# A change to a kernel

A Trainium2 kernel in raw Bass. Each change is traced through the code before it is run; then its result is given, and at the end why.

## The kernel

This version passes the check below. Parts that the changes do not touch are left out, as marked.

~~~python
import concourse.bass as bass
from concourse import mybir
from contextlib import ExitStack
P = 128
CG = 4
UG = 4
UC = CG * UG
RING = 4
NSLOT = RING * UC
W = 48
XR = 4
BT = 7
EARLY = 6
LN_EPS = 1e-5
RANGE_EPS = 1e-8
def build(nc, x, src, dst, etype, weight, W1, root1, b1, W2, root2, b2, W3, b3, out):
    fp32, bf16, i32 = mybir.dt.float32, mybir.dt.bfloat16, mybir.dt.int32
    ALU, ACT, AX = mybir.AluOpType, mybir.ActivationFunctionType, mybir.AxisListType.X
    REDUCE_MAX = bass.bass_isa.ReduceOp.max
    N, D = x.shape
    E = src.shape[0]
    R = W1.shape[0]
    RD = R * D
    NT = -(-N // P)
    last_rows = N - (NT - 1) * P
    ACC = max(NT * P, N + W)
    C = -(-E // P)
    tail_edges = E - (C - 1) * P
    NG = -(-C // CG)
    NU = -(-NG // UG)
    NI = -(-NU // RING)
    last_units = NU - (NI - 1) * RING
    last_chunks = C - (NU - 1) * UC
    CT = -(-C // P)
    MB = -(-CT // 4)
    RW = R * W
    NB = NT // BT
    RAW = RING * UG
    WIN = max(2 * UC * RW, 4 * CT * P)
    full = (CT - 1) * P
    rest = C - full - 1
    LIST_LOADS = (CT > 1) + (rest > 0) + 1 + (tail_edges < P)
# ... lines 43 to 45 left out
    table0 = nc.dram_tensor("table0", (N, D), fp32, kind="Internal").ap()
    table1 = nc.dram_tensor("table1", (NT * P, RD), fp32, kind="Internal").ap()
    table2 = nc.dram_tensor("table2", (NT * P, 2 * D), fp32, kind="Internal").ap()
    gathered = (table0, table1.rearrange("n (r d) -> (n r) d", d=D), table2.rearrange("n (a d) -> (n a) d", d=D))
    ctx = ExitStack()
    with ctx:
        def sb(name, shape, dt=fp32):
            return ctx.enter_context(nc.sbuf_tensor(name, shape, dt))
        def sem(name):
            return ctx.enter_context(nc.semaphore(name))
# ... lines 56 to 71 left out
        x_rows = sb("x_rows", [P, XR, D])
        h_rows = sb("h_rows", [P, XR, D])
        hT = sb("hT", [P, 2, P])
        tile_T = sb("tile_T", [P, 2, P])
        st = sb("st", [P, 2, RD])
        gagg = st[:, 0, :]
        first_f = st[:, 1, 0:P]
        W1s, W2s = sb("W1s", [P, R, D]), sb("W2s", [P, R, D])
        W3s, W3T = sb("W3s", [P, D]), sb("W3T", [P, D])
        root1s, root2s = sb("root1s", [P, D]), sb("root2s", [P, D])
        b1s, b2s = sb("b1s", [P, 1]), sb("b2s", [P, 1])
        b3z, b3row = sb("b3z", [P, D]), sb("b3row", [P, D])
        ident = sb("ident", [P, P])
        zeros = sb("zeros", [P, P])
# ... lines 86 to 92 left out
        extm, extb = sb("extm", [5, 1]), sb("extb", [5, P])
        wscale = sb("wscale", [P, 1])
        small = sb("small", [1, 4])
        flag = sb("flag", [1, 1], i32)
        gtmp = sb("gtmp", [P, 6])
        bank = [ctx.enter_context(nc.psum_tensor(f"bank{k}", [P, 512], fp32)) for k in range(8)]
        list_ps, first_ps, base_ps, w3_ps, ext_ps, extg_ps = bank[4:8], bank[3], bank[4], bank[5], bank[6], bank[7]
        half_ps, mix_ps, wide_ps, own0_ps, turn_ps = bank[0:4], bank[4], bank[5], bank[6], bank[7]
        own_ps = turn_ps[:, P:2 * P]
        agg_ps, fin_ps = bank[0:4], bank[4:6]
        HC = UC // 2
        iota_ps = bank[6][:, 0:W]
        match_ps = bank[6][:, 64:64 + HC * W].rearrange("p (c w) -> p c w", w=W)
        s_first, s_first_f, s_first_t = sem("s_first"), sem("s_first_f"), sem("s_first_t")
        s_list = [sem(f"s_list{k}") for k in range(4)]
        s_weights = sem("s_weights")
        s_const, s_const_d = sem("s_const"), sem("s_const_d")
        s_cast_a, s_cast_d = sem("s_cast_a"), sem("s_cast_d")
        s_turned = sem("s_turned")
# ... lines 112 to 121 left out
        s_agg, s_acc = sem("s_agg"), sem("s_acc")
        s_stats, s_mv, s_std, s_rstd, s_shift, s_norm, s_tab = (
            sem(n) for n in ("s_stats", "s_mv", "s_std", "s_rstd", "s_shift", "s_norm", "s_tab"))
        s_wide, s_half, s_sums, s_mix = (sem(n) for n in ("s_wide", "s_half", "s_sums", "s_mix"))
        s_hturn, s_hT, s_own0, s_own0_add = (sem(n) for n in ("s_hturn", "s_hT", "s_own0", "s_own0_add"))
        s_prep, s_fin, s_fin_a, s_fin_d = (sem(n) for n in ("s_prep", "s_fin", "s_fin_a", "s_fin_d"))
        s_own, s_own_sb, s_zero = sem("s_own"), sem("s_own_sb"), sem("s_zero")
# ... lines 129 to 131 left out
        s_stored = [sem("s_stored0"), sem("s_stored1")]
        s_gidx, s_grow = sem("s_gidx"), sem("s_grow")
        s_gs, s_gwindow, s_gagg, s_gagg_sb, s_gmix, s_gacc = (
            sem(n) for n in ("s_gs", "s_gwindow", "s_gagg", "s_gagg_sb", "s_gmix", "s_gacc"))
        def wait(eng, s, v):
            if isinstance(v, int) and v <= 0:
                return
            eng.wait_ge(s, v)
        def hold(eng, at=None):
            if not isinstance(at, int):
                eng.sem_inc(s_hold)
        def first(b, n):
            return isinstance(b, int) and b < n
        def units(unit, first_unit=0):
            for u in range(first_unit, NU):
                unit(u // RING, u % RING)
        def fours(eng, tile):
            for v in range(XR):
                tile(v, v, 0)
            with eng.Fori(1, NT // XR) as i:
                for v in range(XR):
                    tile(i * XR + v, v, i)
            for v in range(NT % XR):
                tile(NT // XR * XR + v, v, NT // XR)
        def groups_of(u):
            return range(UG) if not isinstance(u, int) else range(min(UG, NG - u * UG))
        def chunks_of(u):
            return UC if not isinstance(u, int) else min(UC, C - u * UC)
        def group_chunks(u, q):
            return CG if not isinstance(u, int) else min(CG, C - (u * UG + q) * CG)
        def columns(t, n=1):
            return acc[:, bass.ds(t * P, n * P)]
        def row_base(r, slot):
            v, k = divmod(slot, UC)
            last = v < last_units - 1 or (v == last_units - 1 and k < last_chunks)
            return 16 * r * (NI - 1 + last)
        def pairs_of(s):
            return len(range(s, NT // 2, 2))
        def stored_by(r, s, n):
            return 16 * ((0, NT // 2, NT // 2 + pairs_of(s))[r] + n)
        def loaded_by(t, n):
            return 16 * (n + 1 + (isinstance(t, int) and t >= NT - 2))
        def x_loads(s):
            return 16 * (pairs_of(s) + ((NT // 2 - 1) % 2 == s))
        def block(b):
            return acc[:, b * BT * P:(b + 1) * BT * P].rearrange("p (t d) -> p t d", d=D)
        def block_parts(b):
            if b < NB - 1:
                return [(0, BT, P)]
            return [(0, BT - 1, P), (BT - 1, BT, last_rows)]
        ZB = EARLY - 1
        TABLED = [16 * sum(len(block_parts(b)) for b in bs) for bs in (range(ZB), range(ZB, NB))]
        def x_blocks(b):
            return 16 * len(block_parts(b))
        program = ctx.enter_context(nc.Block())
        @program.sync
        def _(eng):
            first_edges = src[0:P * P].rearrange("(p e) -> p e", e=P)
            eng.dma_start(first_f.bitcast(i32), first_edges).then_inc(s_first, 16)
            def load_block(b):
                for lo, hi, n in block_parts(b):
                    eng.dma_start(block(b)[0:n, lo:hi, :],
                                  x[(b * BT + lo) * P:(b * BT + hi - 1) * P + n, :].rearrange("(t p) d -> p t d", p=n)
                                  ).then_inc(s_x[b], 16)
# ... lines 196 to 211 left out
            def tile_rows(t):
                return last_rows if t == NT - 1 else P
            def load_pair(to, fr, t, signal):
                s = t % XR
                if t < NT - 2:
                    eng.dma_start(to[:, s:s + 2, :], fr[t * P:(t + 2) * P, :].rearrange("(a p) d -> p a d", p=P)
                                  ).then_inc(signal[s // 2], 16)
                else:
                    for k in range(2):
                        n = tile_rows(t + k)
                        eng.dma_start(to[0:n, s + k, :], fr[(t + k) * P:(t + k) * P + n, :]).then_inc(signal[s // 2], 16)
# ... lines 223 to 249 left out
            for t in range(0, NT, 2):
                s = t // 2 % 2
                eng.wait_ge(s_fin_a, t + (NT + 2))
                eng.wait_ge(s_fin_d, t + 2)
                eng.dma_start(table2[t * P:(t + 2) * P, :].rearrange("(a p) d -> p a d", p=P),
                              st[:, s, :].rearrange("p (a d) -> p a d", a=2)).then_inc(s_stored[s], 16)
            def load_x2(t):
                s = t % XR
                eng.dma_start(x_rows[:, s:s + 2, :], table2[t * P:(t + 2) * P, D:2 * D].rearrange("(a p) d -> p a d", p=P)
                              ).then_inc(s_load[s // 2], 16)
            for s in range(2):
                eng.wait_ge(s_stored[s], stored_by(2, s, 0))
            eng.wait_ge(s_own, NT)
            for t in range(0, XR, 2):
                load_x2(t)
            for t in range(0, NT, 2):
                s = t // 2 % 2
                if t < NT - 2:
                    eng.wait_ge(s_fin_d, t + (NT + 2))
                    eng.dma_start(out[t * P:(t + 2) * P, :].rearrange("(a p) d -> p a d", p=P),
                                  st[:, s, 0:2 * D].rearrange("p (a d) -> p a d", a=2)).then_inc(s_stored[s], 16)
                else:
                    for k in range(2):
                        n = tile_rows(t + k)
                        eng.wait_ge(s_fin_d, t + k + (NT + 1))
                        eng.dma_start(out[(t + k) * P:(t + k) * P + n, :], st[0:n, s, k * D:(k + 1) * D]).then_inc(s_stored[s], 16)
                if t + XR < NT:
                    load_x2(t + XR)
            for s in range(2):
                eng.wait_ge(s_stored[s], stored_by(2, s, x_loads(s) // 16))
        @program.gpsimd
        def _(eng):
            eng.memset(ident[:, :], 0.0).then_inc(s_const, 1)
            eng.wait_ge(s_const, 1)
            eng.affine_select(out=ident[:, :], in_=ident[:, :], compare_op=ALU.not_equal, fill=1.0,
                              base=0, pattern=[[-1, P]], channel_multiplier=1).then_inc(s_const, 1)
            eng.iota(iota[:, :], [[1, RD]], base=0, channel_multiplier=0,
                     allow_small_or_imprecise_dtypes=True).then_inc(s_const, 1)
            eng.iota(first_node[:, :], [[P, NU], [0, UG]], base=0, channel_multiplier=0,
                     allow_small_or_imprecise_dtypes=True).then_inc(s_const, 1)
            def gather(table, slot, signal):
                eng.indirect_dma_start(
                    out=rows[:, slot, :], out_offset=None, in_=table[:, :],
                    in_offset=bass.IndirectOffsetOnAxis(ap=idx[:, slot:slot + 1], axis=0)).then_inc(signal, 16)
            def gather_unit(table, r, i, v):
                u = i * RING + v
                eng.wait_ge(s_idx, u + (r * NU + 1))
                for k in range(chunks_of(u)):
                    gather(table, v * UC + k, s_row[v * UC + k])
            for v in range(RING):
                gather_unit(x, 0, 0, v)
            eng.wait_ge(s_flag, 1)
            narrow = eng.value_load(flag[0:1, 0:1], min_val=0, max_val=1)
            def table_ready(r):
                if r == 0:
                    for k in range(2):
                        eng.wait_ge(s_tabled[k], TABLED[k])
                else:
                    for s in range(2):
                        eng.wait_ge(s_stored[s], stored_by(r, s, 0))
            def fast(r):
                table_ready(r)
                units(lambda i, v: gather_unit(gathered[r], r, i, v), first_unit=0 if r else RING)
            def general(r):
                table_ready(r)
                with eng.Fori(0, C) as c:
                    eng.wait_ge(s_gidx, c + (r * C + 1))
                    hold(eng)
                    gather(gathered[r], 0, s_grow)
# ... lines 319 to 328 left out
        def _(eng):
            def root_of_var(e, p, n):
                eng.wait_ge(s_mv, e + 1)
                eng.activation(std[:, p, 0:n], mv[:, p, 0:n, 1], ACT.Sqrt, bias=eps[:, 0:1]).then_inc(s_std, 1)
            def normalise(out_rows, in_rows, p, k):
                n = out_rows.shape[0]
                return eng.activation(out_rows, in_rows, ACT.Relu, bias=shift[0:n, p, k:k + 1], scale=rstd[0:n, p, k:k + 1])
            def table_rows(b):
                if b + 1 < NB:
                    root_of_var(b + 1, (b + 1) % 2, BT)
                eng.wait_ge(s_shift, b + 1)
                for lo, hi, n in block_parts(b):
                    for t in range(lo, hi):
                        a = block(b)[0:n, t, :]
                        ins = normalise(a, a, b % 2, t)
                ins.then_inc(s_tab, 1)
            eng.wait_ge(s_const_d, N_CONST_D)
            root_of_var(0, 0, BT)
            for b in range(EARLY - 1):
                table_rows(b)
            for a in (0, 2):
                eng.wait_ge(s_list[a], 16 * LIST_LOADS)
                eng.activation(lists[a][:, 0:full], lists[a][:, 0:full].bitcast(i32), ACT.Copy)
                part = lists[a][0:C - full, full:full + P]
                eng.activation(part, part.bitcast(i32), ACT.Copy).then_inc(s_cast_a, 1)
            def copy_lists(a):
                for t in range(MB):
                    n = a * MB + t
                    w = min(512, C - t * 512)
                    eng.wait_ge(s_turned, n + 1)
                    eng.activation((type_col if a == 0 else w_col)[:, t * 512:t * 512 + w], list_ps[n % 4][:, 0:w],
                                   ACT.Copy).then_inc(s_copied_a, 1)
            copy_lists(0)
            copy_lists(3)
            eng.wait_ge(s_tabled[0], TABLED[0])
            eng.memzero(acc[:, 0:ZB * BT * P]).then_inc(s_zero, 1)
            for b in range(EARLY - 1, NB):
                table_rows(b)
# ... lines 367 to 369 left out
            def own_turned(t, s):
                eng.wait_ge(s_hturn, t + 1)
                wait(eng, s_own0, t - 1)
                eng.activation(hT[:, s, :], turn_ps[:, 0:P], ACT.Copy).then_inc(s_hT, 1)
            def prep(r, t, s):
                wait(eng, s_fin, t + (r * NT - 1))
                hold(eng, t)
                if r == 0:
                    eng.activation(tile_T[:, s, :], columns(t), ACT.Relu, bias=b1s[:, 0:1]).then_inc(s_prep, 1)
                else:
                    eng.activation(tile_T[:, s, :], columns(t), ACT.Copy).then_inc(s_prep, 1)
            def finish0(t, s, n):
                eng.wait_ge(s_fin, t + 1)
                wait(eng, s_stored[s], n * 16)
                eng.activation(st[:, s, :], wide_ps[:, :], ACT.Copy).then_inc(s_fin_a, 1)
                eng.wait_ge(s_own, t + 1)
                hold(eng, t)
                eng.activation(columns(t), own_ps, ACT.Identity, bias=b2s[:, 0:1]).then_inc(s_own_sb, 1)
            def finish1(t, v, n, events):
                s = v % 2
                root_of_var(t + events, s, 1)
                eng.wait_ge(s_shift, t + (events + 1))
                eng.wait_ge(s_stored[v // 2], n * 16 + stored_by(1, 0, 0))
                normalise(st[:, v // 2, s * 2 * D:s * 2 * D + D], fin_ps[s][:, 0:D], s, 0).then_inc(s_fin_a, 1)
            def first_round():
                def sums_out(u, v, h, w):
                    eng.wait_ge(s_half, u * 2 + (h + 1))
                    wait(eng, s_mix, u - 1)
                    eng.activation(sums[:, v % 2, 2 * h:2 * h + w, :].rearrange("p g w -> p (g w)"),
                                   half_ps[v % 2 * 2 + h][:, 0:w * RW], ACT.Copy).then_inc(s_sums, 1)
                def unit(i, v):
                    u = i * RING + v
                    for q in range(UG):
                        n = group_chunks(u, q) if first(u, RING) else 0
                        g, p = u * UG + q, q % 2
                        if n:
                            root_of_var(NB + g, p, n)
                        if q == 0 and not first(u, 3):
                            finish0(u - 3, (v - 3) % 2, i * 2 + (v - 3) // 2)
                        if q < 2 and not first(u, 1):
                            sums_out(u - 1, v - 1, q, 2)
                        if q == 2:
                            own_turned(u, v % 2)
                        if n:
                            eng.wait_ge(s_shift, NB + g + 1)
                            for k in range(n):
                                slot = rows[:, v * UC + q * CG + k, :]
                                ins = normalise(slot, slot, p, k)
                            ins.then_inc(s_norm, 1)
                        if q == UG - 1 and not first(u, 2):
                            eng.wait_ge(s_acc, u * UG)
                            eng.wait_ge(s_own0_add, u - 1)
                            prep(0, u - 2, v % 2)
                units(unit)
                sums_out(NU - 1, NU - 1, 0, 2)
                sums_out(NU - 1, NU - 1, 1, NG - (NU - 1) * UG - 2)
                finish0(NT - 3, (NT - 3) % 2, (NT - 3) // 2)
                eng.wait_ge(s_acc, NG)
                eng.wait_ge(s_own0_add, NT)
                prep(0, NT - 2, (NT - 2) % 2)
                prep(0, NT - 1, (NT - 1) % 2)
                for t in range(NT - 2, NT):
                    finish0(t, t % 2, t // 2)
            def fast(r):
                def unit(i, v):
                    u = i * RING + v
                    if r == 1 and not first(u, 2):
                        finish1(u - 2, (u - 2) % XR, (u - 2) // XR, NB + RAW)
                    if not first(u, 1):
                        eng.wait_ge(s_acc, u * UG + (r * NG + UG) if not isinstance(u, int) else r * NG + min(u * UG + UG, NG))
                        prep(r, u - 1, (v - 1) % 2)
                units(unit)
                prep(r, NT - 1, (NT - 1) % 2)
                if r == 1:
                    for t in range(NT - 2, NT):
                        finish1(t, t % XR, t // XR, NB + RAW)
            def general(r):
                if r == 0:
                    with eng.Fori(0, C) as c:
                        with eng.Fori(0, NT) as v:
                            event = c * NT + v + 1
                            eng.wait_ge(s_gagg, event)
                            eng.activation(gagg, agg_ps[0][:, :], ACT.Copy).then_inc(s_gagg_sb, 1)
                eng.wait_ge(s_gacc, (r + 1) * C * NT)
                def tile(t, v, i):
                    s = v % 2
                    if r == 0:
                        own_turned(t, s)
                        eng.wait_ge(s_own0_add, t + 1)
                    prep(r, t, s)
                    if r == 0:
                        finish0(t, s, i * 2 + v // 2)
                    elif r == 1:
                        finish1(t, v, i, NB)
                fours(eng, tile)
# ... lines 465 to 472 left out
        def _(eng):
            eng.wait_ge(s_const, 2)
            eng.wait_ge(s_first_f, 1)
            eng.transpose(first_ps[:, 0:P], first_f, ident[:, :]).then_inc(s_first_t, 1)
            def copied(n):
                a, t = divmod(n, MB)
                return (s_copied_a, t + 1 + (MB if a == 3 else 0)) if a in (0, 3) else (s_copied_d, (a - 1) * MB + t + 1)
            cast = ((s_cast_a, 1), (s_cast_d, 1), (s_cast_a, 2), (s_list[3], 16 * LIST_LOADS))
            for n in range(4 * MB):
# ... lines 482 to 486 left out
                for t in range(4 * t4, min(4 * t4 + 4, CT)):
                    k = min(P, C - t * P)
                    ins = eng.transpose(list_ps[n % 4][:, (t % 4) * P:(t % 4) * P + k], lists[a][0:k, t * P:(t + 1) * P],
                                        ident[0:k, 0:k])
                ins.then_inc(s_turned, 1)
            eng.wait_ge(s_const_d, N_CONST_D)
            eng.wait_ge(*copied(4 * MB - 4))
            eng.wait_ge(s_copied_d, 2 * MB)
            eng.matmul(base_ps[:, 0:NG], row0[:, :], key_col[:, 0:C:CG], start=True, stop=True).then_inc(s_base, 1)
            eng.wait_ge(*copied(4 * MB - 3))
            eng.wait_ge(s_weights, 16 * N_WEIGHTS)
            eng.transpose(w3_ps[:, 0:P], W3s[:, :], ident[:, :])
            eng.matmul(w3_ps[:, P:P + D], row0[:, :], b3z[:, :], start=True, stop=True).then_inc(s_w3, 1)
            eng.wait_ge(s_copied_a, 2 * MB)
            eng.wait_ge(s_ext, 1)
            eng.transpose(ext_ps[0:5, 0:P], ext[:, :], ident[:, :]).then_inc(s_ext_t, 1)
            eng.wait_ge(s_ext_b, 1)
            eng.matmul(extg_ps[:, 0:5], extb[:, :], ident[0:5, 0:5], start=True, stop=True).then_inc(s_ext_t, 1)
            eng.wait_ge(s_base_c, 1)
            eng.wait_ge(s_w3c, 1)
            eng.wait_ge(s_flag, 1)
            narrow = eng.value_load(flag[0:1, 0:1], min_val=0, max_val=1)
            def mix(rhs, w):
                for k in range(R):
                    ins = eng.matmul(mix_ps[:, 0:w], W1s[:, k, :], rhs(k), start=(k == 0), stop=(k == R - 1))
                return ins
            def own_turn(i, t, slot):
                eng.wait_ge(s_hload[slot // 2], loaded_by(t, i))
                wait(eng, s_own_sb, t - 2)
                eng.transpose(turn_ps[:, 0:P], h_rows[:, slot, :], ident[:, :]).then_inc(s_hturn, 1)
            def own0(t, s):
                eng.wait_ge(s_hT, t + 1)
                wait(eng, s_own0_add, t)
                eng.matmul(own0_ps[:, 0:P], root1s[:, :], hT[:, s, :], start=True, stop=True).then_inc(s_own0, 1)
            def finish0(t, s, x_slot):
                eng.wait_ge(s_prep, t + 1)
                wait(eng, s_fin_a, t)
                eng.matmul(wide_ps[:, :], tile_T[:, s, :], W2s[:, :, :].rearrange("p r d -> p (r d)"),
                           start=True, stop=True).then_inc(s_fin, 1)
                wait(eng, s_own_sb, t)
                eng.matmul(own_ps, root2s[:, :], tile_T[:, s, :], start=True, stop=False)
                eng.matmul(own_ps, x_rows[:, x_slot, :], ident[:, :], start=False, stop=True).then_inc(s_own, 1)
            def finish(r, t, s):
                eng.wait_ge(s_prep, t + (r * NT + 1))
                if r == 1 and first(t, 2):
                    eng.wait_ge(s_fin_a, NT)
                    eng.wait_ge(s_acc, NG)
                elif r == 1:
                    eng.wait_ge(s_fin_a, t + (NT - 1))
                elif first(t, 2):
                    eng.wait_ge(s_fin_a, 2 * NT)
                wait(eng, s_fin_d, t + ((r - 1) * NT - 1))
                if r == 1:
                    eng.transpose(fin_ps[s][:, 0:D], tile_T[:, s, :], ident[:, :]).then_inc(s_fin, 1)
                else:
                    eng.matmul(fin_ps[s][:, 0:D], tile_T[:, s, :], W3T[:, :], start=True, stop=True).then_inc(s_fin, 1)
            def first_round():
                def mix_unit(u, v, w):
                    eng.wait_ge(s_sums, u * 2 + 2)
                    wait(eng, s_acc, u * UG)
                    mix(lambda k: sums[:, v % 2, 0:w, k * W:(k + 1) * W], w * W).then_inc(s_mix, 1)
                def unit(i, v):
                    u = i * RING + v
                    for q in range(UG):
                        h = q // 2
                        if q in groups_of(u):
                            n = group_chunks(u, q)
                            g = u * UG + q
                            eng.wait_ge(s_wide, g + 1)
                            if q % 2 == 0:
                                wait(eng, s_sums, u * 2 + (h - 3))
                            if first(u, RING):
                                eng.wait_ge(s_norm, g + 1)
                            for k in range(n):
                                if not first(u, RING):
                                    slot = v * UC + q * CG + k
                                    eng.wait_ge(s_row[slot], i * 16 + (row_base(0, slot) + 16))
                                ins = eng.matmul(half_ps[v % 2 * 2 + h][:, q % 2 * RW:(q % 2 + 1) * RW], rows[:, v * UC + q * CG + k, :],
                                                 wide[:, v % 2, q * CG + k, :], start=(k == 0), stop=(k == n - 1))
                            if q % 2 == 1 or q == groups_of(u)[-1]:
                                ins.then_inc(s_half, 1)
                        if q == 1:
                            own_turn(i, u, v)
                            if not first(u, 1):
                                mix_unit(u - 1, v - 1, UG)
                    own0(u, v % 2)
                    if not first(u, 2):
                        finish0(u - 2, v % 2, (v - 2) % XR)
                units(unit)
                mix_unit(NU - 1, NU - 1, NG - (NU - 1) * UG)
                for t in range(NT - 2, NT):
                    finish0(t, t % 2, t % XR)
            def fast(r):
                def unit(i, v):
                    u = i * RING + v
                    eng.wait_ge(s_window, u * 2 + ((r - 1) * 2 * NU + 2))
                    if not first(u, RING) or r > 1:
                        eng.wait_ge(s_acc, u * UG + (r * NG - (RING - 1) * UG) if not first(u, RING) else r * NG)
                    for q in groups_of(u):
                        n = group_chunks(u, q)
                        for k in range(n):
                            slot = v * UC + q * CG + k
                            eng.wait_ge(s_row[slot], i * 16 + (row_base(r, slot) + 16))
                            ins = eng.matmul(agg_ps[v][:, q * W:(q + 1) * W], rows[:, slot, :], window[:, slot, :],
                                             start=(k == 0), stop=(k == n - 1))
                    ins.then_inc(s_agg, 1)
                    if not first(u, 2):
                        finish(r, u - 2, v % 2)
                if r == 1:
                    eng.wait_ge(s_sums, 2 * NU)
                units(unit)
                for t in range(NT - 2, NT):
                    finish(r, t, t % 2)
            def general(r):
                with eng.Fori(0, C) as c:
                    eng.wait_ge(s_grow, c * 16 + (r * C * 16 + 16))
                    hold(eng)
                    with eng.Fori(0, NT) as v:
                        event = c * NT + v + (r * C * NT + 1)
                        eng.wait_ge(s_gwindow, event)
                        if r == 0:
                            eng.matmul(agg_ps[0][:, :], rows[:, 0, :], gwindow, start=True, stop=True).then_inc(s_gagg, 1)
                            eng.wait_ge(s_gagg_sb, event)
                            mix(lambda k: gagg[:, k * P:(k + 1) * P], P).then_inc(s_gmix, 1)
                        else:
                            eng.matmul(mix_ps[:, 0:P], rows[:, 0, :], gwindow[:, 0:P], start=True, stop=True).then_inc(s_gmix, 1)
                def tile(t, v, i):
                    if r == 0:
                        own_turn(i, t, v)
                        own0(t, v % 2)
                        finish0(t, v % 2, v)
                    else:
                        finish(r, t, v % 2)
                eng.wait_ge(s_gacc, (r + 1) * C * NT)
                fours(eng, tile)
# ... lines 622 to 629 left out
        def _(eng):
            steps = [0]
            def link(ins):
                steps[0] += 1
                ins.then_inc(s_step, 1)
                eng.wait_ge(s_step, steps[0])
            eng.wait_ge(s_first, 16)
# ... lines 637 to 639 left out
            eng.memset(eps[:, :], LN_EPS).then_inc(s_const_d, 1)
            eng.memset(zeros[:, :], 0.0).then_inc(s_const_d, 1)
            eng.memset(row0[0:1, :], 1.0).then_inc(s_const_d, 1)
            eng.wait_ge(s_first_t, 1)
            for u in range(RING):
                eng.tensor_copy(idx[:, u * UC:(u + 1) * UC], first_ps[:, u * UC:(u + 1) * UC]).then_inc(s_idx, 1)
            def mean_and_var(e, p, sources):
                hold(eng, e)
                for k, rows_k in enumerate(sources):
                    ins = eng.bn_stats(stats[0:rows_k.shape[0], p, k, :], rows_k)
                ins.then_inc(s_stats, 1)
                eng.wait_ge(s_stats, e + 1)
                hold(eng, e)
                for k, rows_k in enumerate(sources):
                    n = rows_k.shape[0]
                    ins = eng.bn_aggr(mv[0:n, p, k, :], stats[0:n, p, k, :])
                ins.then_inc(s_mv, 1)
            def scale_and_shift(e, p, n):
                eng.wait_ge(s_std, e + 1)
                eng.reciprocal(rstd[:, p, 0:n], std[:, p, 0:n]).then_inc(s_rstd, 1)
                eng.wait_ge(s_rstd, e + 1)
                eng.scalar_tensor_tensor(out=shift[:, p, 0:n], in0=mv[:, p, 0:n, 0], scalar=-1.0, in1=rstd[:, p, 0:n],
                                         op0=ALU.mult, op1=ALU.mult).then_inc(s_shift, 1)
            def table_stats(b):
                eng.wait_ge(s_x[b], x_blocks(b))
                mean_and_var(b, b % 2, [block(b)[0:n, t, :] for lo, hi, n in block_parts(b) for t in range(lo, hi)])
# ... lines 666 to 735 left out
            eng.tensor_copy(W3T[:, :], w3_ps[:, 0:P])
            eng.tensor_copy(b3row[:, :], w3_ps[:, P:P + D]).then_inc(s_w3c, 1)
            def clear_rest():
                eng.wait_ge(s_tabled[1], TABLED[1])
                eng.memset(acc[:, ZB * BT * P:ACC], 0.0).then_inc(s_zero, 1)
            eng.wait_ge(s_flag, 1)
            narrow = eng.value_load(flag[0:1, 0:1], min_val=0, max_val=1)
            def bases(u, n):
                return nc.values_load_multi_w_load_instructions(
                    base_i[0:1, bass.ds(u * UG, n)], engines=(mybir.EngineType.DVE,), min_val=0, max_val=N - 1,
                    skip_runtime_bounds_check_because="the lists name nodes of the graph alone")[1]
            def add(r, g, base, sums_ps):
                a = acc[:, bass.ds(base, W)]
                wait(eng, s_acc, g + r * NG)
                eng.tensor_tensor(a, a, sums_ps, ALU.add).then_inc(s_acc, 1)
            def add_own0(t):
                a = columns(t)
                eng.wait_ge(s_own0, t + 1)
                eng.tensor_tensor(a, a, own0_ps[:, 0:P], ALU.add).then_inc(s_own0_add, 1)
            def finish1(t, v, n, events):
                s = v % 2
                eng.wait_ge(s_fin, t + (NT + 1))
                mean_and_var(t + events, s, [fin_ps[s][:, 0:D]])
                eng.wait_ge(s_stored[v // 2], n * 16 + stored_by(1, 0, 0))
                eng.tensor_tensor(st[:, v // 2, s * 2 * D + D:s * 2 * D + 2 * D], fin_ps[s][:, 0:D], b3row[:, :], ALU.add).then_inc(s_fin_d, 1)
                eng.tensor_copy(columns(t), zeros[:, :]).then_inc(s_zero, 1)
                scale_and_shift(t + events, s, 1)
            def finish2(t, v, n):
                h, s = v // 2, v % 2
                eng.wait_ge(s_fin, t + (2 * NT + 1))
                eng.wait_ge(s_stored[h], n * 16 + stored_by(2, h, 0))
                eng.wait_ge(s_load[h], n * 16 + (x_loads(h) + 16))
                eng.tensor_tensor(st[:, h, s * D:(s + 1) * D], fin_ps[s][:, 0:D], x_rows[:, v, :], ALU.add).then_inc(s_fin_d, 1)
            def sums_ready(r):
                if r == 1:
                    eng.wait_ge(s_own_sb, NT)
                elif r == 2:
                    eng.wait_ge(s_zero, NT + 2)
            def table_rows(to, fr, r):
                if r == 2:
                    return eng.tensor_scalar(to, fr, 2.0, None, ALU.mult)
                return eng.tensor_copy(to, fr)
            def take_idx(code, c, v, n, r=0):
                table_rows(idx[:, v * UC:v * UC + n], code[:, bass.ds(c, n)], r).then_inc(s_idx, 1)
            def first_round():
                def adds(u, v, w):
                    base = bases(u, w)
                    if first(u, 1):
                        clear_rest()
                        eng.wait_ge(s_zero, 2)
                    eng.wait_ge(s_mix, u + 1)
                    wait(eng, s_own0_add, u)
                    for q in range(w):
                        add(0, u * UG + q, base[q], mix_ps[:, q * W:(q + 1) * W])
                def unit(i, v):
                    u = i * RING + v
                    for q in range(UG):
                        n = group_chunks(u, q) if q in groups_of(u) else 0
                        g, p = u * UG + q, q % 2
                        raw = n if first(u, RING) else 0
                        if raw:
                            for k in range(n):
                                eng.wait_ge(s_row[v * UC + q * CG + k], 16)
                            mean_and_var(NB + g, p, [rows[:, v * UC + q * CG + k, :] for k in range(n)])
                        if n:
                            if q == 0 and not first(u, 2):
                                eng.wait_ge(s_half, u * 2 - 2)
                            for k in range(n):
                                c = u * UC + (q * CG + k)
                                ins = eng.tensor_scalar(wide[:, v % 2, q * CG + k, :], iota[:, 0:RW], key0[:, bass.ds(c, 1)],
                                                        sw_col[:, bass.ds(c, 1)], ALU.is_equal, ALU.mult)
                            ins.then_inc(s_wide, 1)
                            if raw:
                                scale_and_shift(NB + g, p, n)
                        if q == 1 and not first(u, 1) and (not isinstance(u, int) or u + RING - 1 < NU):
                            eng.wait_ge(s_half, u * 2)
                            take_idx(src_col, u * UC + (RING - 1) * UC, (v - 1) % RING, chunks_of(u + RING - 1))
                        if q == 2 and not first(u, 1):
                            adds(u - 1, v - 1, UG)
                        if q == 3 and not first(u, 1):
                            eng.wait_ge(s_acc, u * UG)
                            add_own0(u - 1)
                units(unit)
                adds(NU - 1, NU - 1, NG - (NU - 1) * UG)
                eng.wait_ge(s_acc, NG)
                add_own0(NT - 1)
            def fast(r):
                code, wt = (code_col, sw_col) if r < 2 else (src_col, w_col)
                def weigh(c, v, h, n, u):
                    lo, n = h * HC, min(HC, n - h * HC)
                    slots = window[:, v * UC + lo:v * UC + lo + n, :]
                    part = u * 2 + ((r - 1) * 2 * NU + h + 1)
                    wait(eng, s_window, part - 1)
                    eng.tensor_tensor(match_ps[:, 0:n, :], iota_ps.unsqueeze(1).to_broadcast([P, n, W]),
                                      rel[:, bass.ds(c + lo, n)].unsqueeze(2).to_broadcast([P, n, W]),
                                      ALU.is_equal).then_inc(s_eq, 1)
                    eng.wait_ge(s_eq, part)
                    eng.tensor_tensor(slots, match_ps[:, 0:n, :],
                                      wt[:, bass.ds(c + lo, n)].unsqueeze(2).to_broadcast([P, n, W]),
                                      ALU.mult).then_inc(s_window, 1)
                if r == 1:
                    eng.wait_ge(s_half, 2 * NU)
                    eng.wait_ge(s_own0_add, NT)
                    link(eng.tensor_copy(iota_ps, iota[:, 0:W]))
                for u in range(RING):
                    take_idx(code, u * UC, u, UC, r)
                for u in range(RING):
                    for h in range(2):
                        weigh(u * UC, u, h, UC, u)
                sums_ready(r)
                def unit(i, v):
                    u = i * RING + v
                    eng.wait_ge(s_agg, u + ((r - 1) * NU + 1))
                    ahead = not isinstance(u, int) or u + RING < NU
                    n = chunks_of(u + RING) if ahead else 0
                    c = u * UC + RING * UC
                    base = bases(u, len(groups_of(u)))
                    for q in groups_of(u):
                        add(r, u * UG + q, base[q], agg_ps[v][:, q * W:(q + 1) * W])
                        if ahead and q == 0:
                            take_idx(code, c, v, n, r)
                        if ahead and q in (1, 2):
                            weigh(c, v, q - 1, n, u + RING)
                    if not first(u, 2):
                        finish(u - 2, (u - 2) % XR, (u - 2) // XR)
                def finish(t, v, n):
                    if r == 1:
                        finish1(t, v, n, NB + RAW)
                    else:
                        finish2(t, v, n)
                units(unit)
                for t in range(NT - 2, NT):
                    finish(t, t % XR, t // XR)
            def general(r):
                code, weights = ((src_col, sw_col), (code_col, sw_col), (src_col, w_col))[r]
                if r == 0:
                    eng.wait_ge(s_clear, 1)
                    clear_rest()
                    eng.wait_ge(s_zero, 2)
                sums_ready(r)
                pre, per = 3, 8 if r == 0 else 2
                with eng.Fori(0, C) as c:
                    start, at, wt, ty, ok, key = (gtmp[:, k:k + 1] for k in range(6))
                    done = c * (NT * per + pre) + (0, C * (NT * 8 + 3), C * (NT * 10 + 6))[r]
                    table_rows(idx[:, 0:1], code[:, bass.ds(c, 1)], r).then_inc(s_gidx, 1)
                    eng.memset(start, 0.0).then_inc(s_gs, 1)
                    eng.tensor_copy(wt, weights[:, bass.ds(c, 1)]).then_inc(s_gs, 1)
                    eng.tensor_scalar(ty, type_col[:, bass.ds(c, 1)], float(P), 1.0, ALU.mult, ALU.add).then_inc(s_gs, 1)
                    with eng.Fori(0, NT) as v:
                        event = c * NT + v + (r * C * NT + 1)
                        so_far = done + v * per + pre
                        eng.wait_ge(s_gs, so_far)
                        eng.tensor_tensor(at, key_col[:, bass.ds(c, 1)], start, ALU.subtract).then_inc(s_gs, 1)
                        if r == 0:
                            eng.wait_ge(s_gs, so_far + 1)
                            eng.tensor_scalar(ok, at, 0.0, None, ALU.is_ge).then_inc(s_gs, 1)
                            eng.tensor_scalar(key, at, float(P), None, ALU.is_lt).then_inc(s_gs, 1)
                            eng.wait_ge(s_gs, so_far + 3)
                            eng.tensor_tensor(ok, ok, key, ALU.mult).then_inc(s_gs, 1)
                            eng.tensor_tensor(at, at, ty, ALU.add).then_inc(s_gs, 1)
                            eng.wait_ge(s_gs, so_far + 5)
                            eng.tensor_tensor(at, at, ok, ALU.mult).then_inc(s_gs, 1)
                            eng.wait_ge(s_gs, so_far + 6)
                            eng.tensor_scalar(at, at, -1.0, None, ALU.add).then_inc(s_gs, 1)
                        eng.wait_ge(s_gs, so_far + (per - 1))
                        width = RD if r == 0 else P
                        eng.tensor_scalar(gwindow[:, 0:width], iota[:, 0:width], at, wt,
                                          ALU.is_equal, ALU.mult).then_inc(s_gwindow, 1)
                        eng.tensor_scalar(start, start, float(P), None, ALU.add).then_inc(s_gs, 1)
                        a = columns(v)
                        eng.wait_ge(s_gmix, event)
                        eng.tensor_tensor(a, a, mix_ps[:, 0:P], ALU.add).then_inc(s_gacc, 1)
                        eng.wait_ge(s_gacc, event)
                def tile(t, v, i):
                    if r == 0:
                        add_own0(t)
                    elif r == 1:
                        finish1(t, v, i, NB)
                    else:
                        finish2(t, v, i)
                fours(eng, tile)
# ... lines 917 to 923 left out
N_CONST_D = 3
N_WEIGHTS = 8
_INS = ['x', 'src', 'dst', 'edge_type_4', 'edge_weight', 'L0_gnn_W1', 'L0_gnn_root1', 'L0_gnn_b1', 'L0_gnn_W2',
        'L0_gnn_root2', 'L0_gnn_b2', 'L1_gnn_W', 'L1_gnn_b']
def kernel(**inputs):
# ... lines 929 to 934 left out
    for name in _INS:
        a = _np.ascontiguousarray(inputs[name])
        arrays[f"in_{name}_dram"] = a
        args.append(nc.dram_tensor(f"in_{name}_dram", a.shape, _mybir.dt.from_np(a.dtype), kind="ExternalInput").ap())
    x = inputs['x']
    args.append(nc.dram_tensor("out_0_dram", tuple(x.shape), _mybir.dt.float32, kind="ExternalOutput").ap())
# ... lines 941 to 944 left out
~~~

## The check

Each version is built for the chip and then run in the instruction-level simulator with its race detector on. The run must end, and the outputs must be finite and agree with the reference within bounds. A version can fail by a data race, a semaphore race, a deadlock, NaN or inf, wrong values, a read of memory that it has not written, or a refusal by the build. The simulator fills memory that was never written with NaN and refuses most reads of bytes that still belong to an earlier tile. The race detector takes semaphore waits and drains, with what follows from them, as order. Queue order serves between TensorE's matmuls and transposes, except in the row-tile case below; on another engine it does not order a compute instruction's write after an earlier compute instruction's read, whatever the distance. It also counts as data races, when nothing orders them, two engines on one PSUM bank and 32-partition quadrant, reads included; two matmuls from different row tiles of one tiling mode into one bank and quadrant; and two Pool instructions in which different Q7 cores both read or both write the same 16 partitions, the cores being counted from each operand's start partition. A wait on an engine's compute instruction covers its earlier compute instructions. Most reads of SBUF or PSUM bytes last written under another tensor's name are refused, padding included.

## Change 1, to the kernel above

~~~diff
--- before.py
+++ after.py
@@ -99,7 +99,7 @@
         list_ps, first_ps, base_ps, w3_ps, ext_ps, extg_ps = bank[4:8], bank[3], bank[4], bank[5], bank[6], bank[7]
         half_ps, mix_ps, wide_ps, own0_ps, turn_ps = bank[0:4], bank[4], bank[5], bank[6], bank[7]
         own_ps = turn_ps[:, P:2 * P]
-        agg_ps, fin_ps = bank[0:4], bank[4:6]
+        agg_ps, fin_ps, end_ps = bank[0:4], bank[4:6], bank[7]
         HC = UC // 2
         iota_ps = bank[6][:, 0:W]
         match_ps = bank[6][:, 64:64 + HC * W].rearrange("p (c w) -> p c w", w=W)
@@ -173,6 +173,10 @@
             return 16 * (n + 1 + (isinstance(t, int) and t >= NT - 2))
         def x_loads(s):
             return 16 * (pairs_of(s) + ((NT // 2 - 1) % 2 == s))
+        def fin_of(t, s):
+            return end_ps if isinstance(t, int) and t == NT - 1 else fin_ps[s]
+        def wide_of(t):
+            return half_ps[t - (NT - 2)] if isinstance(t, int) and t >= NT - 2 else wide_ps
         def block(b):
             return acc[:, b * BT * P:(b + 1) * BT * P].rearrange("p (t d) -> p t d", d=D)
         def block_parts(b):
@@ -305,7 +309,7 @@
                     for k in range(2):
                         eng.wait_ge(s_tabled[k], TABLED[k])
                 else:
-                    for s in range(2):
+                    for s in ((1, 0) if r == 1 else (0, 1)):
                         eng.wait_ge(s_stored[s], stored_by(r, s, 0))
             def fast(r):
                 table_ready(r)
@@ -378,19 +382,31 @@
                     eng.activation(tile_T[:, s, :], columns(t), ACT.Relu, bias=b1s[:, 0:1]).then_inc(s_prep, 1)
                 else:
                     eng.activation(tile_T[:, s, :], columns(t), ACT.Copy).then_inc(s_prep, 1)
-            def finish0(t, s, n):
+            def wide_out(t, s, n):
                 eng.wait_ge(s_fin, t + 1)
                 wait(eng, s_stored[s], n * 16)
-                eng.activation(st[:, s, :], wide_ps[:, :], ACT.Copy).then_inc(s_fin_a, 1)
+                eng.activation(st[:, s, :], wide_of(t)[:, :], ACT.Copy).then_inc(s_fin_a, 1)
+            def own_out(t):
                 eng.wait_ge(s_own, t + 1)
                 hold(eng, t)
                 eng.activation(columns(t), own_ps, ACT.Identity, bias=b2s[:, 0:1]).then_inc(s_own_sb, 1)
+            def finish0(t, s, n):
+                wide_out(t, s, n)
+                own_out(t)
             def finish1(t, v, n, events):
                 s = v % 2
                 root_of_var(t + events, s, 1)
                 eng.wait_ge(s_shift, t + (events + 1))
                 eng.wait_ge(s_stored[v // 2], n * 16 + stored_by(1, 0, 0))
-                normalise(st[:, v // 2, s * 2 * D:s * 2 * D + D], fin_ps[s][:, 0:D], s, 0).then_inc(s_fin_a, 1)
+                normalise(st[:, v // 2, s * 2 * D:s * 2 * D + D], fin_of(t, s)[:, 0:D], s, 0).then_inc(s_fin_a, 1)
+            def finish1_last(events):
+                t = NT - 2
+                h = t // 2 % 2
+                root_of_var(t + events, 0, 2)
+                eng.wait_ge(s_shift, t + (events + 1))
+                eng.wait_ge(s_stored[h], t // XR * 16 + stored_by(1, 0, 0))
+                for k in range(2):
+                    normalise(st[:, h, k * 2 * D:k * 2 * D + D], fin_of(t + k, k)[:, 0:D], 0, k).then_inc(s_fin_a, 1)
             def first_round():
                 def sums_out(u, v, h, w):
                     eng.wait_ge(s_half, u * 2 + (h + 1))
@@ -423,13 +439,17 @@
                 units(unit)
                 sums_out(NU - 1, NU - 1, 0, 2)
                 sums_out(NU - 1, NU - 1, 1, NG - (NU - 1) * UG - 2)
-                finish0(NT - 3, (NT - 3) % 2, (NT - 3) // 2)
+                wide_out(NT - 3, (NT - 3) % 2, (NT - 3) // 2)
                 eng.wait_ge(s_acc, NG)
                 eng.wait_ge(s_own0_add, NT)
                 prep(0, NT - 2, (NT - 2) % 2)
+                eng.wait_ge(s_own, NT - 2)
                 prep(0, NT - 1, (NT - 1) % 2)
+                own_out(NT - 3)
                 for t in range(NT - 2, NT):
-                    finish0(t, t % 2, t // 2)
+                    wide_out(t, t % 2, t // 2)
+                for t in range(NT - 2, NT):
+                    own_out(t)
             def fast(r):
                 def unit(i, v):
                     u = i * RING + v
@@ -441,8 +461,7 @@
                 units(unit)
                 prep(r, NT - 1, (NT - 1) % 2)
                 if r == 1:
-                    for t in range(NT - 2, NT):
-                        finish1(t, t % XR, t // XR, NB + RAW)
+                    finish1_last(NB + RAW)
             def general(r):
                 if r == 0:
                     with eng.Fori(0, C) as c:
@@ -518,14 +537,19 @@
                 eng.wait_ge(s_hT, t + 1)
                 wait(eng, s_own0_add, t)
                 eng.matmul(own0_ps[:, 0:P], root1s[:, :], hT[:, s, :], start=True, stop=True).then_inc(s_own0, 1)
-            def finish0(t, s, x_slot):
+            def wide_in(t, s):
                 eng.wait_ge(s_prep, t + 1)
-                wait(eng, s_fin_a, t)
-                eng.matmul(wide_ps[:, :], tile_T[:, s, :], W2s[:, :, :].rearrange("p r d -> p (r d)"),
+                if not isinstance(t, int) or t < NT - 2:
+                    wait(eng, s_fin_a, t)
+                eng.matmul(wide_of(t)[:, :], tile_T[:, s, :], W2s[:, :, :].rearrange("p r d -> p (r d)"),
                            start=True, stop=True).then_inc(s_fin, 1)
+            def own_in(t, s, x_slot):
                 wait(eng, s_own_sb, t)
                 eng.matmul(own_ps, root2s[:, :], tile_T[:, s, :], start=True, stop=False)
                 eng.matmul(own_ps, x_rows[:, x_slot, :], ident[:, :], start=False, stop=True).then_inc(s_own, 1)
+            def finish0(t, s, x_slot):
+                wide_in(t, s)
+                own_in(t, s, x_slot)
             def finish(r, t, s):
                 eng.wait_ge(s_prep, t + (r * NT + 1))
                 if r == 1 and first(t, 2):
@@ -537,9 +561,9 @@
                     eng.wait_ge(s_fin_a, 2 * NT)
                 wait(eng, s_fin_d, t + ((r - 1) * NT - 1))
                 if r == 1:
-                    eng.transpose(fin_ps[s][:, 0:D], tile_T[:, s, :], ident[:, :]).then_inc(s_fin, 1)
+                    eng.transpose(fin_of(t, s)[:, 0:D], tile_T[:, s, :], ident[:, :]).then_inc(s_fin, 1)
                 else:
-                    eng.matmul(fin_ps[s][:, 0:D], tile_T[:, s, :], W3T[:, :], start=True, stop=True).then_inc(s_fin, 1)
+                    eng.matmul(fin_of(t, s)[:, 0:D], tile_T[:, s, :], W3T[:, :], start=True, stop=True).then_inc(s_fin, 1)
             def first_round():
                 def mix_unit(u, v, w):
                     eng.wait_ge(s_sums, u * 2 + 2)
@@ -570,12 +594,15 @@
                             if not first(u, 1):
                                 mix_unit(u - 1, v - 1, UG)
                     own0(u, v % 2)
+                    if u == NU - 1:
+                        mix_unit(u, v, NG - u * UG)
                     if not first(u, 2):
                         finish0(u - 2, v % 2, (v - 2) % XR)
                 units(unit)
-                mix_unit(NU - 1, NU - 1, NG - (NU - 1) * UG)
                 for t in range(NT - 2, NT):
-                    finish0(t, t % 2, t % XR)
+                    wide_in(t, t % 2)
+                for t in range(NT - 2, NT):
+                    own_in(t, t % 2, t % XR)
             def fast(r):
                 def unit(i, v):
                     u = i * RING + v
@@ -589,11 +616,13 @@
                             eng.wait_ge(s_row[slot], i * 16 + (row_base(r, slot) + 16))
                             ins = eng.matmul(agg_ps[v][:, q * W:(q + 1) * W], rows[:, slot, :], window[:, slot, :],
                                              start=(k == 0), stop=(k == n - 1))
-                    ins.then_inc(s_agg, 1)
-                    if not first(u, 2):
-                        finish(r, u - 2, v % 2)
+                        if q == groups_of(u)[-1]:
+                            ins.then_inc(s_agg, 1)
+                        if q == 1 and not first(u, 2):
+                            finish(r, u - 2, v % 2)
                 if r == 1:
                     eng.wait_ge(s_sums, 2 * NU)
+                    eng.wait_ge(s_fin_a, NT)
                 units(unit)
                 for t in range(NT - 2, NT):
                     finish(r, t, t % 2)
@@ -755,17 +784,29 @@
             def finish1(t, v, n, events):
                 s = v % 2
                 eng.wait_ge(s_fin, t + (NT + 1))
-                mean_and_var(t + events, s, [fin_ps[s][:, 0:D]])
+                mean_and_var(t + events, s, [fin_of(t, s)[:, 0:D]])
                 eng.wait_ge(s_stored[v // 2], n * 16 + stored_by(1, 0, 0))
-                eng.tensor_tensor(st[:, v // 2, s * 2 * D + D:s * 2 * D + 2 * D], fin_ps[s][:, 0:D], b3row[:, :], ALU.add).then_inc(s_fin_d, 1)
+                eng.tensor_tensor(st[:, v // 2, s * 2 * D + D:s * 2 * D + 2 * D], fin_of(t, s)[:, 0:D], b3row[:, :], ALU.add).then_inc(s_fin_d, 1)
                 eng.tensor_copy(columns(t), zeros[:, :]).then_inc(s_zero, 1)
                 scale_and_shift(t + events, s, 1)
+            def finish1_last(events):
+                t = NT - 2
+                h = t // 2 % 2
+                eng.wait_ge(s_fin, t + (NT + 2))
+                mean_and_var(t + events, 0, [fin_of(t + k, k)[:, 0:D] for k in range(2)])
+                eng.wait_ge(s_stored[h], t // XR * 16 + stored_by(1, 0, 0))
+                for k in range(2):
+                    eng.tensor_tensor(st[:, h, k * 2 * D + D:k * 2 * D + 2 * D], fin_of(t + k, k)[:, 0:D], b3row[:, :],
+                                      ALU.add).then_inc(s_fin_d, 1)
+                scale_and_shift(t + events, 0, 2)
+                for k in range(2):
+                    eng.tensor_copy(columns(t + k), zeros[:, :]).then_inc(s_zero, 1)
             def finish2(t, v, n):
                 h, s = v // 2, v % 2
                 eng.wait_ge(s_fin, t + (2 * NT + 1))
                 eng.wait_ge(s_stored[h], n * 16 + stored_by(2, h, 0))
                 eng.wait_ge(s_load[h], n * 16 + (x_loads(h) + 16))
-                eng.tensor_tensor(st[:, h, s * D:(s + 1) * D], fin_ps[s][:, 0:D], x_rows[:, v, :], ALU.add).then_inc(s_fin_d, 1)
+                eng.tensor_tensor(st[:, h, s * D:(s + 1) * D], fin_of(t, s)[:, 0:D], x_rows[:, v, :], ALU.add).then_inc(s_fin_d, 1)
             def sums_ready(r):
                 if r == 1:
                     eng.wait_ge(s_own_sb, NT)
@@ -845,27 +886,30 @@
                 sums_ready(r)
                 def unit(i, v):
                     u = i * RING + v
-                    eng.wait_ge(s_agg, u + ((r - 1) * NU + 1))
                     ahead = not isinstance(u, int) or u + RING < NU
                     n = chunks_of(u + RING) if ahead else 0
                     c = u * UC + RING * UC
                     base = bases(u, len(groups_of(u)))
+                    if not first(u, 2):
+                        finish(u - 2, (u - 2) % XR, (u - 2) // XR)
+                    eng.wait_ge(s_agg, u + ((r - 1) * NU + 1))
                     for q in groups_of(u):
                         add(r, u * UG + q, base[q], agg_ps[v][:, q * W:(q + 1) * W])
                         if ahead and q == 0:
                             take_idx(code, c, v, n, r)
                         if ahead and q in (1, 2):
                             weigh(c, v, q - 1, n, u + RING)
-                    if not first(u, 2):
-                        finish(u - 2, (u - 2) % XR, (u - 2) // XR)
                 def finish(t, v, n):
                     if r == 1:
                         finish1(t, v, n, NB + RAW)
                     else:
                         finish2(t, v, n)
                 units(unit)
-                for t in range(NT - 2, NT):
-                    finish(t, t % XR, t // XR)
+                if r == 1:
+                    finish1_last(NB + RAW)
+                else:
+                    for t in range(NT - 2, NT):
+                        finish2(t, t % XR, t // XR)
             def general(r):
                 code, weights = ((src_col, sw_col), (code_col, sw_col), (src_col, w_col))[r]
                 if r == 0:
~~~

### Trace

1. The diff, hunk by hunk.
 - Names: `end_ps` = bank 7; `fin_of(t, s)` gives it for tile NT-1; `wide_of(t)` gives banks 0 and 1 for tiles NT-2 and NT-1.
 - Pool: the order of two `s_stored` waits for r = 1.
 - ACT: `finish0` is split into `wide_out` and `own_out`; adds `finish1_last`; reorders the tail of `first_round`.
 - PE: `finish0` is split into `wide_in` and `own_in`, without the `s_fin_a` wait for the last two tiles; the last `mix_unit` moves into unit NU-1; `finish` moves after group 1; `fast(1)` gains a wait on `s_fin_a`.
 - DVE: adds `finish1_last`; `finish` moves before the `s_agg` wait and the adds.

2. Sizes. The code needs NU = NT (one tile per unit), NT even and NT = NB*7 with NB ≥ 6. The input shapes are not printed; NT = 42 serves as the trial value, so NT-2 = 40 and NT-1 = 41. `wide_ps` takes R*D columns, so RD = 512 and D = 128. Every `fast` and `first_round` index is a Python int.

3. Can the moved last mix deadlock? PE in unit 41 runs `own0(41)`, then `mix_unit(41)`, which waits `s_sums` ≥ 84. ACT emits those two sums after unit 41, whose last step is `prep(0, 39)`. That needs `s_acc` ≥ 164, `s_own0_add` ≥ 40 and `s_fin` ≥ 38. DVE gives 164 in its unit 41 after `s_mix` = 41, which PE raised at q = 1; tile 37's `s_fin` came in PE unit 39. ACT's `finish0(38)` at q = 0 needs `s_fin`, `s_own` ≥ 39, raised in PE unit 40. Nothing there needs PE's `finish0(39)`, so no cycle. Bank 4 is free by `wait(eng, s_acc, u * UG)`.

4. The first-round tail, value by value.
 - PE: `wide_in(39)` needs `s_prep` 40 and `s_fin_a` 39; `own_in(39)` needs `s_own_sb` 39. Both came from ACT's `finish0(38)`.
 - ACT: `wide_out(39)` needs `s_fin` 40; `prep(40)`; `wait_ge(s_own, NT - 2)` = 40, met by `own_in(39)`; `prep(41)`; `own_out(39)`.
 - PE: `wide_in(40)` and `wide_in(41)` need `s_prep` 41 and 42; `own_in(40)` needs `s_own_sb` 40.
 - ACT: `wide_out(40)` and `wide_out(41)` need `s_fin` 41 and 42, then `own_out(40)` needs `s_own` 41; PE's `own_in(41)` needs `s_own_sb` 41.
 Each wait is met by an earlier item.

5. Is `tile_T` overwritten too soon? Slot 1 held tile 39, read by `wide_in(39)` and the `root2s` product of `own_in(39)`. The new `s_own` ≥ 40 wait precedes `prep(41)`. Slot 0 held tile 38, covered by `own_out(38)`'s `s_own` ≥ 39. Closed.

6. Banks 0 and 1 under `wide_of`. Their last use is unit 40 (v = 0, halves 0 and 1), read by `sums_out(40)` on ACT. Unit 41 uses banks 2 and 3. PE passed `s_sums` ≥ 84 before `wide_in(40)`, so the missing `s_fin_a` wait loses nothing: each tile has its own bank. Afterwards `fast(1)` writes `agg_ps[0]`, bank 0; the added `eng.wait_ge(s_fin_a, NT)` covers both `wide_out` reads. In the general path bank 0's ACT read is ordered by `s_gagg_sb`, and later general rounds do not write banks 0 to 3.

7. Other order lost with the removed wait? `own_in(40)` reads `x_rows`, whose first-round loading lines are partly left out. Formerly it followed `s_fin_a` ≥ 40 and `s_own_sb` ≥ 40; the latter comes from `own_out(39)`, issued after `wide_out(39)`, and a wait on an engine's compute instruction covers its earlier compute instructions. Nothing is lost there. `own_in(41)` follows `own_out(40)`, after `wide_out(41)`, which is stronger than before.

8. Bank 7 as `end_ps`. Round 1's transpose of tile 41 waits `s_prep` ≥ 84; ACT's `prep(1, 41)` is issued after `own_out(41)`, the last reader of `own_ps`. Round 2's tile 41 waits `s_fin_d` ≥ 82, and PE had waited `s_fin_a` ≥ 84 at its first tiles. PE, ACT and DVE all select through `fin_of`; in the general path the last two tiles are ints on all three, outside the `Fori`. Consistent.

9. DVE round 1, unit u, with `finish1(u-2)` first. It needs `s_fin` for u-2, raised by PE in unit u after group 1. PE needs `prep(1, u-2)`, which ACT does in unit u-1 after `s_acc` ≥ NG + 4u, the adds through unit u-1: already done. For u = 2 that is NG + 8. PE's groups 0 and 1 need windows and indices that DVE made in unit u-4 or before the loop. `scale_and_shift` needs ACT's square root at the start of ACT unit u, before its wait for the adds of u. No cycle. Round 2 is the same chain without the normalisation.

10. Does the earlier clearing of `columns(u-2)` harm unit u's adds? `prep(1, u-2)` already read that tile without waiting for unit u, so a real contribution from u could not be needed there. Were a window to overlap, would clear and add race? The clear precedes `scale_and_shift`, whose reciprocal raises `s_rstd` and whose `wait_ge(s_rstd, e + 1)` covers the clear. In the other direction, the `s_fin` wait carries prep's read and `s_acc`.

11. `finish1_last`: event e = 40 + NB + RAW follows tile 39's event by one on every statistics semaphore, and no later printed fast code counts them. It waits `s_fin` ≥ 84, both transposes. h = 0 and the wait is 16*(21 + 10); pairs 0, 2, ..., 18 of half 0 are ten stores, right. `s_fin_a` and `s_fin_d` each gain 2, `s_zero` 2, so `sums_ready(2)` sees NT + 2. `mv` and `std` row p = 0 with n = 2 fits, since earlier calls use n up to 7.

12. Do ACT and DVE meet in bank 4 or 7? Both DVE adds are issued before `scale_and_shift`; ACT's `normalise` waits `s_shift`, which covers them. Old readers of `shift` and `rstd` row 0 on ACT precede its new `s_std`, which DVE awaits. Later DVE clears touch no PSUM.

13. `s_agg` is raised on the last group's final matmul, and the last unit has at least 3 groups since `NG - (NU - 1) * UG - 2` must be positive. So `finish` at q = 1 always runs. Its output lies in banks 4, 5 or 7, away from the open `agg_ps` bank. Pool's swapped waits keep both conditions.

14. Weighing: no fault found. The riskiest new access is the last tiles' wide product in banks 0 and 1, reused as `agg_ps`; `eng.wait_ge(s_fin_a, NT)` closes it. What remains is the omitted sync and ending lines. The forecast is that the check passes.

Verdict before the run: it passes the check (chance of passing: 89 in 100).

### Result

The version passed the check. It also gave the right result on a Trainium2 chip.

## Why change 1 passed

A near version failed with a data race:

~~~text
RaceCondition: Single-core race (core 0)
WRITE(tile_T) without proper synchronization with prior op READ(tile_T) which is PE instruction #2496, but this WRITE is only synchronized with PE instructions through #2495.
Prior Instruction I-24285 :  PE Matmult wait:S[s_own_sb]>=95 out=[dt.float32@bank7_set+128:[[512, 128], [1, 128]]] in=[dt.float32@tile_T_set+128:[[256, 128], [1, 128]], dt.float32@root2s_set:[[128, 128], [1, 128]]] start_tensor_calc=True stop_tensor_calc=False tile_size=(128, 128) tile_position=(0, 0) 
[cut]
~~~

From that version to this one:

~~~diff
--- before.py
+++ after.py
@@ -444,4 +444,5 @@
                 eng.wait_ge(s_own0_add, NT)
                 prep(0, NT - 2, (NT - 2) % 2)
+                eng.wait_ge(s_own, NT - 2)
                 prep(0, NT - 1, (NT - 1) % 2)
                 own_out(NT - 3)
~~~

The place where the near version broke is slot 1 of `tile_T`. The old ACT tail ran `finish0(NT - 3, ...)` whole, so its `eng.wait_ge(s_own, t + 1)`, which is `s_own` ≥ NT-2, preceded `prep(0, NT - 1, ...)`. The change issues only `wide_out(NT - 3, ...)` first and moves `own_out(NT - 3)` behind that prep.

The prep's own wait, `wait(eng, s_fin, t + (r * NT - 1))`, covers only the wide product, since `s_fin` is raised there. On PE the product with `root2s` comes afterwards and still reads `tile_T`.

The message fits. `S[s_own_sb]>=95` comes from `wait(eng, s_own_sb, t)`, so t = 95. Offset 128 of `tile_T` is slot 1. The conflicting write is cut from the message, but the line that differs stands directly before `prep(0, NT - 1, ...)`, the one write of `tile_T` that it orders; with NT = 98 that is tile 97, also slot 1, and its `s_fin` ≥ 96 reaches the wide product of tile 95. That agrees with a write synchronized through #2495 while the read is #2496.

`eng.wait_ge(s_own, NT - 2)` waits for 96, raised by the last matmul of `own_in(95)`, and so covers the read. The deciding rule, that a wait on an engine's compute instruction covers its earlier compute instructions, is in the stated check; the message shows that it does not reach the next one.

The trace in hindsight. Step 5 decided it: it asks whether `tile_T` is overwritten too soon and closes slot 1 with the new `s_own` wait. Its trial NT of 42 gives tiles 39 and 41 with a wait for 40. The message's 95 implies NT = 98, hence tiles 95 and 97 with a wait for 96, the same parity and order.

Step 14 ranked `eng.wait_ge(s_fin_a, NT)` as the closing line of the riskiest access; the near run bears on step 5's line instead. No run of a version without the `s_fin_a` wait is shown.

Steps 7 and 14 touch left-out sync lines. The pass settles those doubts for the checker's run, and the chip gave the right result.

To carry over. When a combined finishing step is split and one half is moved behind a buffer's next write, list the waits that leave with that half, and check that the write still waits for the last matmul reading the slot, not just for an earlier one.
